# Start-up constants, inverse squaring matmuls, output-operand splitting and per-half output stores reworked in the three-layer conv and projection kernel

A Trainium2 kernel in raw Bass, reviewed for correctness before it was run.

## The reference

~~~python
import numpy as np
import jax
import jax.numpy as jnp
def _softmax(x, axis=-1):
    return jax.nn.softmax(x, axis=axis)
def _gelu(x):
    return jax.nn.gelu(x, approximate=True)
def _silu(x):
    return jax.nn.silu(x)
def _sigmoid(x):
    return jax.nn.sigmoid(x)
def _layernorm(x, axis=-1, eps=1e-5):
    m = jnp.mean(x, axis=axis, keepdims=True)
    v = jnp.var(x, axis=axis, keepdims=True)
    return (x - m) / jnp.sqrt(v + eps)
def _scatter_add(tgt, idx, src, axis=0):
    return tgt.at[idx].add(src)
def _segment_sum(src, seg, n):
    return jax.ops.segment_sum(src, seg, n)
kernel_name = 'mk_conv_seq_d1_conv_nchw256_1ffa40'
def setup_inputs(seed: int = 0):
    np.random.seed(seed)
    _w = jnp.asarray
    def _rec_inputs():
        import jax
        import jax.numpy as jnp
        _gk = jax.random.key(seed)
        x = -7.109e-05 + 0.9999 * jax.random.normal(jax.random.fold_in(_gk, 1), (16, 256, 128, 128), jnp.float32)
        return x
    x = _rec_inputs()
    def _L0_conv_setup():
        import jax, jax.numpy as jnp
        import numpy as np
        B, C, H, W, K = (16, 256, 128, 128, 64)
        BN_EPS = 1e-05
        L1_EPS = 1e-06
        def _conv1x1(x, w, b):
            return jnp.einsum('bchw,kc->bkhw', x, w) + b[None, :, None, None]
        def _bn_lrelu(x, g, be, m, v):
            scale = g / jnp.sqrt(v + BN_EPS)
            x = (x - m[None, :, None, None]) * scale[None, :, None, None] + be[None, :, None, None]
            return jnp.where(x > 0, x, 0.1 * x)
        key = jax.random.key(seed)
        ks = jax.random.split(key, 24)
        d = {}
        d['x'] = jax.random.normal(ks[0], (B, C, H, W), jnp.float32)
        d['w0'] = jax.random.normal(ks[1], (K, C), jnp.float32) * 0.05
        d['b0'] = jax.random.normal(ks[2], (K,), jnp.float32) * 0.01
        d['g0'] = 1.0 + 0.1 * jax.random.normal(ks[3], (K,), jnp.float32)
        d['be0'] = jax.random.normal(ks[4], (K,), jnp.float32) * 0.01
        d['m0'] = jax.random.normal(ks[5], (K,), jnp.float32) * 0.1
        d['v0'] = 0.5 + jax.random.uniform(ks[6], (K,), jnp.float32)
        d['w1'] = jax.random.normal(ks[7], (K, K), jnp.float32) * 0.1
        d['b1'] = jax.random.normal(ks[8], (K,), jnp.float32) * 0.01
        d['g1'] = 1.0 + 0.1 * jax.random.normal(ks[9], (K,), jnp.float32)
        d['be1'] = jax.random.normal(ks[10], (K,), jnp.float32) * 0.01
        d['m1'] = jax.random.normal(ks[11], (K,), jnp.float32) * 0.1
        d['v1'] = 0.5 + jax.random.uniform(ks[12], (K,), jnp.float32)
        d['w2'] = jax.random.normal(ks[13], (K, K), jnp.float32) * 0.1
        d['b2'] = jax.random.normal(ks[14], (K,), jnp.float32) * 0.01
        d['g2'] = 1.0 + 0.1 * jax.random.normal(ks[15], (K,), jnp.float32)
        d['be2'] = jax.random.normal(ks[16], (K,), jnp.float32) * 0.01
        d['m2'] = jax.random.normal(ks[17], (K,), jnp.float32) * 0.1
        d['v2'] = 0.5 + jax.random.uniform(ks[18], (K,), jnp.float32)
        return d
    _L0_conv_all = _L0_conv_setup()
    _L0_conv_in = {k: v for k, v in _L0_conv_all.items() if k in ('w0', 'b0', 'g0', 'be0', 'm0', 'v0', 'w1', 'b1', 'g1', 'be1', 'm1', 'v1', 'w2', 'b2', 'g2', 'be2', 'm2', 'v2', )}
    del _L0_conv_all
    return {
        "x": x,
        "L0_conv_w0": _L0_conv_in["w0"],
        "L0_conv_b0": _L0_conv_in["b0"],
        "L0_conv_g0": _L0_conv_in["g0"],
        "L0_conv_be0": _L0_conv_in["be0"],
        "L0_conv_m0": _L0_conv_in["m0"],
        "L0_conv_v0": _L0_conv_in["v0"],
        "L0_conv_w1": _L0_conv_in["w1"],
        "L0_conv_b1": _L0_conv_in["b1"],
        "L0_conv_g1": _L0_conv_in["g1"],
        "L0_conv_be1": _L0_conv_in["be1"],
        "L0_conv_m1": _L0_conv_in["m1"],
        "L0_conv_v1": _L0_conv_in["v1"],
        "L0_conv_w2": _L0_conv_in["w2"],
        "L0_conv_b2": _L0_conv_in["b2"],
        "L0_conv_g2": _L0_conv_in["g2"],
        "L0_conv_be2": _L0_conv_in["be2"],
        "L0_conv_m2": _L0_conv_in["m2"],
        "L0_conv_v2": _L0_conv_in["v2"],
    }
def reference(x, L0_conv_w0, L0_conv_b0, L0_conv_g0, L0_conv_be0, L0_conv_m0, L0_conv_v0, L0_conv_w1, L0_conv_b1, L0_conv_g1, L0_conv_be1, L0_conv_m1, L0_conv_v1, L0_conv_w2, L0_conv_b2, L0_conv_g2, L0_conv_be2, L0_conv_m2, L0_conv_v2):
    import jax
    import jax.numpy as jnp
    def _L0_conv_ref(x, w0, b0, g0, be0, m0, v0, w1, b1, g1, be1, m1, v1, w2, b2, g2, be2, m2, v2):
        import jax, jax.numpy as jnp
        import numpy as np
        B, C, H, W, K = (16, 256, 128, 128, 64)
        BN_EPS = 1e-05
        L1_EPS = 1e-06
        def _conv1x1(x, w, b):
            return jnp.einsum('bchw,kc->bkhw', x, w) + b[None, :, None, None]
        def _bn_lrelu(x, g, be, m, v):
            scale = g / jnp.sqrt(v + BN_EPS)
            x = (x - m[None, :, None, None]) * scale[None, :, None, None] + be[None, :, None, None]
            return jnp.where(x > 0, x, 0.1 * x)
        residual = _bn_lrelu(_conv1x1(x, w0, b0), g0, be0, m0, v0)
        out = _bn_lrelu(_conv1x1(residual, w1, b1), g1, be1, m1, v1)
        out = _bn_lrelu(_conv1x1(out, w2, b2), g2, be2, m2, v2)
        sub = out + residual
        b_, c_, h_, w_ = x.shape
        hw = h_ * w_
        Vt = sub.reshape(b_, K, hw)
        Vt = Vt / (L1_EPS + jnp.sum(jnp.abs(Vt), axis=2, keepdims=True))
        mat = jnp.einsum('bkn,bjn->bkj', Vt, Vt)
        mat_inv = jnp.linalg.inv(mat)
        proj = jnp.einsum('bkj,bjn->bkn', mat_inv, Vt)
        xf = x.reshape(b_, c_, hw)
        pf = jnp.einsum('bkn,bcn->bkc', proj, xf)
        out = jnp.einsum('bkn,bkc->bcn', Vt, pf)
        return out.reshape(b_, c_, h_, w_)
    def _gn(v, G=32, eps=1e-5):
        B_, C_, H_, W_ = v.shape
        g = v.reshape(B_, G, C_ // G, H_, W_)
        m = jnp.mean(g, axis=(2, 3, 4), keepdims=True)
        s = jnp.var(g, axis=(2, 3, 4), keepdims=True)
        return ((g - m) / jnp.sqrt(s + eps)).reshape(v.shape)
    def _ln_c(v, eps=1e-6):
        m = jnp.mean(v, axis=1, keepdims=True)
        s = jnp.var(v, axis=1, keepdims=True)
        return (v - m) / jnp.sqrt(s + eps)
    def _ln_t(v, eps=1e-5):
        m = jnp.mean(v, axis=-1, keepdims=True)
        s = jnp.var(v, axis=-1, keepdims=True)
        return (v - m) / jnp.sqrt(s + eps)
    def _to_tokens(v):
        B_, C_, H_, W_ = v.shape
        return v.reshape(B_, C_, H_ * W_).transpose(0, 2, 1)
    def _from_tokens(t, like):
        B_, C_, H_, W_ = like.shape
        return t.transpose(0, 2, 1).reshape(B_, C_, H_, W_)
    x = _L0_conv_ref(x, L0_conv_w0, L0_conv_b0, L0_conv_g0, L0_conv_be0, L0_conv_m0, L0_conv_v0, L0_conv_w1, L0_conv_b1, L0_conv_g1, L0_conv_be1, L0_conv_m1, L0_conv_v1, L0_conv_w2, L0_conv_b2, L0_conv_g2, L0_conv_be2, L0_conv_m2, L0_conv_v2)
    return x
_drawn_inputs = setup_inputs
def setup_inputs(seed=0):
    import zlib
    import numpy as np
    out = dict(_drawn_inputs(seed))
    spreads = {}
    factors = {'L0_conv_b0': 7.321,
     'L0_conv_be0': 7.379,
     'L0_conv_b1': 8.0,
     'L0_conv_be1': 8.0,
     'L0_conv_b2': 7.833,
     'L0_conv_g2': 3.878,
     'L0_conv_be2': 7.045,
     'L0_conv_v2': 2.887}
    for name, (base, spread) in spreads.items():
        noise = np.random.default_rng([zlib.crc32(name.encode()), seed]).standard_normal(out[name].shape)
        drawn = base * np.exp(spread * noise) if base else spread * noise
        out[name] = jnp.asarray(drawn.astype(out[name].dtype))
    for name, factor in factors.items():
        out[name] = (out[name] * factor).astype(out[name].dtype)
    return out
~~~

## The kernel before

This version passed the check below.

~~~python
from contextlib import ExitStack
import concourse.bass as bass
from concourse import mybir
F32 = mybir.dt.float32
F32R = mybir.dt.float32r
ACT = mybir.ActivationFunctionType
ALU = mybir.AluOpType
AX = mybir.AxisListType
P = 128
BN_EPS = 1e-5
L1_EPS = 1e-6
SLOPE = 0.1
SUM_HALVES, TURN_GRAM, TURN_SCALED, FIRST_POWER = 0, 1, 2, 3
POWERS = 24
FIRST_FIX = FIRST_POWER + POWERS
FIXES = 3
PROJECT = FIRST_FIX + 2 * FIXES
SLOTS = PROJECT + 1
CHAIN = 8
def projection_kernel(nc, x, layers, out):
    B, C, H, W = x.shape
    K = layers[0]["w"].shape[0]
    N = H * W
    HALF = N // 2
    CH = 512
    STEPS = HALF // CH
    UNITS = STEPS // 2
    CT = C // P
    Q = CH // P
    GW = C + K
    assert K == 64 and CT == 2 and UNITS == 8 and Q == 4
    x_view = x.rearrange("b (ct c) h w -> b c ct (h w)", ct=CT)
    out_view = out.rearrange("b (ct c) h w -> b c ct (h w)", ct=CT)
    with ExitStack() as ctx:
        def sb(name, shape, dt=F32):
            return ctx.enter_context(nc.sbuf_tensor(name, shape, dt))
        def sem(name):
            return ctx.enter_context(nc.semaphore(name))
        ident = sb("ident", [P, P])
        fold = sb("fold", [P, K])
        spread = sb("spread", [P, P])
        minus_half = sb("minus_half", [P, 3])
        vecs = sb("vecs", [P, 5, 3])
        bn_scale = sb("bn_scale", [P, 3])
        bn_bias = sb("bn_bias", [P, 3])
        bn_tmp = sb("bn_tmp", [P, 2, 3])
        w0 = sb("w0", [K, C])
        w12 = sb("w12", [P, 2, P])
        w0T = sb("w0T", [P, CT, K])
        w12T = sb("w12T", [P, 2, P])
        xs = sb("xs", [P, 2, CT, 2, CH])
        y = sb("y", [P, 3, CH])
        r = sb("r", [P, 2, CH])
        o1 = sb("o1", [P, CH])
        o2 = sb("o2", [P, 2, CH])
        s_now = sb("s_now", [P, 2, CH])
        s_all = sb("s_all", [P, 2 * STEPS * CH])
        abs_out = sb("abs_out", [P, CH])
        l1_parts = sb("l1_parts", [P, 2 * STEPS])
        turned = sb("turned", [P, 2, Q, 2, GW])
        gram_s = sb("gram_s", [P, GW + 2])
        gram = sb("gram", [K, GW + 2])
        l1e = sb("l1e", [K, 1])
        d = sb("d", [K, 1])
        row_sums = sb("row_sums", [K, 1])
        e = sb("e", [K, 1])
        de = sb("de", [K, 1])
        amat = sb("amat", [K, K])
        square = sb("square", [P, K])
        scaled = sb("scaled", [P, K])
        powers = sb("powers", [P, 2, 2 * K])
        target = sb("target", [P, C])
        proj = sb("proj", [P, C])
        proj_hi = sb("proj_hi", [P, C], F32R)
        proj_lo = sb("proj_lo", [P, C], F32R)
        s_split = sb("s_split", [P, 2, 2, CH], F32R)
        out_s = sb("out_s", [P, 2, CT, 2, CH])
        gram_ps = ctx.enter_context(nc.psum_tensor("gram_ps", [P, CH], F32))
        conv_ps = ctx.enter_context(nc.psum_tensor("conv_ps", [P, 2, CH], F32))
        turn_ps = ctx.enter_context(nc.psum_tensor("turn_ps", [P, 2, CH], F32))
        out_ps = ctx.enter_context(nc.psum_tensor("out_ps", [P, 2, CH], F32))
        inv_ps = ctx.enter_context(nc.psum_tensor("inv_ps", [P, CH], F32))
        weights_loaded = sem("weights_loaded")
        vecs_loaded = sem("vecs_loaded")
        w12_zeroed = sem("w12_zeroed")
        ident_zeroed = sem("ident_zeroed")
        ident_ready = sem("ident_ready")
        var_ready = sem("var_ready")
        root_ready = sem("root_ready")
        const_step = sem("const_step")
        const_ready = sem("const_ready")
        weights_turned = sem("weights_turned")
        weights_ready = sem("weights_ready")
        x_loaded = [sem("x_loaded0"), sem("x_loaded1")]
        conv_ready = [sem(f"conv{i}_ready") for i in range(3)]
        y_ready = [sem(f"y{i}_ready") for i in range(3)]
        act_ready = [sem(f"act{i}_ready") for i in range(3)]
        s_ready = sem("s_ready")
        s_kept = sem("s_kept")
        abs_done = sem("abs_done")
        x_turned = sem("x_turned")
        x_evac_dve = sem("x_evac_dve")
        x_evac_act = sem("x_evac_act")
        s_turned = sem("s_turned")
        s_evac = sem("s_evac")
        gram_done = sem("gram_done")
        gram_saved = sem("gram_saved")
        inv_operand = sem("inv_operand")
        inv_product = sem("inv_product")
        inv_step = sem("inv_step")
        rows_summed = sem("rows_summed")
        rows_rooted = sem("rows_rooted")
        proj_ready = sem("proj_ready")
        proj_spread = sem("proj_spread")
        proj_hi_ready = sem("proj_hi_ready")
        proj_split = sem("proj_split")
        split_hi = sem("split_hi")
        split_done = sem("split_done")
        out_ready = [sem("out_ready0"), sem("out_ready1")]
        out_evac = [sem("out_evac0"), sem("out_evac1")]
        out_stored = [sem("out_stored0"), sem("out_stored1")]
        block = ctx.enter_context(nc.Block())
        def wait(eng, s, value):
            if not isinstance(value, int) or value > 0:
                eng.wait_ge(s, value)
        def run(eng, unit):
            unit(0, 0, "first", True, False, False)
            with eng.Fori(1, UNITS) as u:
                unit(0, u, "mid", True, False, False)
            image(eng, unit, 1, True, True, False)
            image(eng, unit, 2, True, True, True)
            with eng.Fori(3, B) as b:
                image(eng, unit, b, True, True, True)
            image(eng, unit, B, False, True, True)
            image(eng, unit, B + 1, False, False, True)
        def image(eng, unit, b, feats, inv, outs):
            unit(b, 0, "first", feats, inv, outs)
            with eng.Fori(1, UNITS - 1) as u:
                unit(b, u, "mid", feats, inv, outs)
            unit(b, UNITS - 1, "last", feats, inv, outs)
        def slots_of(kind, u, s):
            if kind == "first":
                return {1: SUM_HALVES, 2: TURN_GRAM, 3: TURN_SCALED} if s else {}
            if kind == "mid":
                at = FIRST_POWER + 4 * (u - 1) + 2 * s
                return {1: at, 3: at + 1}
            at = FIRST_FIX + 4 * s
            return {place: at + place for place in range(4) if at + place < SLOTS}
        def turns_last(b, kind, s, feats):
            first = kind == "first" and s == 0
            return (feats or first and isinstance(b, int) and b == B) and not (
                first and isinstance(b, int) and b == 0)
        @block.sync
        def _(sp):
            def pixels(view, g, s):
                return view[g // UNITS, :, :, bass.ds((2 * (g % UNITS) + s) * 2 * CH, 2 * CH)]
            def load(g, s):
                wait(sp, x_turned, 4 * (2 * g + s - 1))
                sp.dma_start(xs[:, s].rearrange("p ct h n -> p ct (h n)"), pixels(x_view, g, s)
                             ).then_inc(x_loaded[s], 16)
            def store(g, s):
                for bank in range(2):
                    wait(sp, out_evac[bank], 2 * (2 * g + s) + 2)
                sp.dma_start(pixels(out_view, g, s),
                             out_s[:, s].rearrange("p ct h n -> p ct (h n)")).then_inc(out_stored[s], 16)
            lag = 2 * UNITS + 1
            load(0, 0)
            load(0, 1)
            with sp.Fori(1, lag) as g:
                load(g, 0)
                load(g, 1)
            with sp.Fori(lag, B * UNITS) as g:
                store(g - lag, 0)
                load(g, 0)
                store(g - lag, 1)
                load(g, 1)
            with sp.Fori(B * UNITS - lag, B * UNITS) as g:
                store(g, 0)
                store(g, 1)
            sp.wait_ge(out_stored[0], 16 * B * UNITS)
            sp.wait_ge(out_stored[1], 16 * B * UNITS)
        @block.gpsimd
        def _(pool):
            nc.gpsimd.memset(ident[:], 0.0).then_inc(ident_zeroed, 1)
            nc.gpsimd.memset(minus_half[:], -0.5).then_inc(ident_zeroed, 1)
            pool.wait_ge(ident_zeroed, 2)
            nc.gpsimd.affine_select(out=ident[:], in_=ident[:], compare_op=ALU.not_equal, fill=1.0,
                                    base=0, pattern=[[-1, P]], channel_multiplier=1
                                    ).then_inc(ident_ready, 1)
            pool.wait_ge(var_ready, 1)
            nc.gpsimd.tensor_tensor(bn_tmp[:, 1], bn_tmp[:, 0], minus_half[:], ALU.pow
                                    ).then_inc(root_ready, 1)
            def unit(b, u, kind, feats, inv, outs):
                for s in range(2):
                    t = 2 * (b * UNITS + u) + s
                    if inv and kind == "first" and s == 1:
                        pool.wait_ge(rows_summed, b)
                        nc.gpsimd.tensor_tensor(e[:], row_sums[:], minus_half[0:K, 0:1], ALU.pow
                                                ).then_inc(rows_rooted, 1)
                    if feats:
                        pool.wait_ge(act_ready[2], t + 1)
                        if outs:
                            pool.wait_ge(split_done, t - 2 * STEPS + 1)
                        nc.gpsimd.tensor_tensor(s_all[:, bass.ds((t % (2 * STEPS)) * CH, CH)], r[:, s],
                                                o2[:, s], ALU.add).then_inc(s_kept, 1)
            run(pool, unit)
        @block.tensor
        def _(pe):
            pe.wait_ge(ident_ready, 1)
            pe.wait_ge(weights_loaded, 16 * 5)
            for ct in range(CT):
                nc.tensor.transpose(conv_ps[:, 0, ct * K:(ct + 1) * K], w0[:, ct * P:(ct + 1) * P],
                                    ident[0:K, 0:K])
            for i in range(2):
                last = nc.tensor.transpose(conv_ps[:, 1, i * P:(i + 1) * P], w12[:, i], ident[:])
            last.then_inc(weights_turned, 1)
            pe.wait_ge(weights_ready, 1)
            pe.wait_ge(const_ready, 1)
            def inverse_slot(b, slot, n):
                pe.wait_ge(inv_operand, (b - 1) * SLOTS + n + 1)
                if slot == "halves":
                    mm = nc.tensor.matmul(inv_ps[0:K, 0:GW + 2], fold[:], gram_s[:], start=True, stop=True)
                elif slot == "turn":
                    mm = nc.tensor.matmul(inv_ps[0:K, 0:K], square[:], ident[:, 0:K], start=True, stop=True)
                elif slot in (0, 1):
                    mm = nc.tensor.matmul(inv_ps[0:K, 0:2 * K], powers[:, slot, 0:K], powers[:, slot],
                                          start=True, stop=True)
                elif slot == "test":
                    mm = nc.tensor.matmul(inv_ps[0:K, 0:K], scaled[:], powers[:, 0, K:2 * K],
                                          start=True, stop=True)
                elif slot == "fix":
                    mm = nc.tensor.matmul(inv_ps[0:K, 0:K], powers[:, 0, K:2 * K], square[:],
                                          start=True, stop=True)
                else:
                    mm = nc.tensor.matmul(inv_ps[0:K, 0:C], powers[:, 0, K:2 * K], target[:],
                                          start=True, stop=True)
                mm.then_inc(inv_product, 1)
            def unit(b, u, kind, feats, inv, outs):
                for s in range(2):
                    t = 2 * (b * UNITS + u) + s
                    tc = t - 2 * STEPS
                    prev = turns_last(b, kind, s, feats)
                    slots = slots_of(kind, u, s) if inv else {}
                    def conv0():
                        pe.wait_ge(x_loaded[s], 16 * (b * UNITS + u + 1))
                        wait(pe, y_ready[1], t)
                        for ct in range(CT):
                            for h in range(2):
                                mm = nc.tensor.matmul(conv_ps[h * K:(h + 1) * K, 0, :], w0T[:, ct],
                                                      xs[:, s, ct, h], start=(ct == 0), stop=(ct == CT - 1))
                        mm.then_inc(conv_ready[0], 1)
                    def conv1():
                        pe.wait_ge(act_ready[0], t + 1)
                        nc.tensor.matmul(conv_ps[:, 0, :], w12T[:, 0], r[:, s], start=True, stop=True
                                         ).then_inc(conv_ready[1], 1)
                    def conv2():
                        pe.wait_ge(act_ready[1], t + 1)
                        wait(pe, s_evac, t)
                        nc.tensor.matmul(conv_ps[:, 1, :], w12T[:, 1], o1[:], start=True, stop=True
                                         ).then_inc(conv_ready[2], 1)
                    def turn_x(q):
                        if q == 0:
                            wait(pe, x_evac_act, t)
                        elif q == 1:
                            wait(pe, x_evac_dve, 3 * t)
                        else:
                            pe.wait_ge(x_evac_dve, 3 * t + q - 1)
                        for h in range(2):
                            for ct in range(CT):
                                mm = nc.tensor.transpose(turn_ps[:, q % 2, (h * CT + ct) * P:(h * CT + ct + 1) * P],
                                                         xs[:, s, ct, h, q * P:(q + 1) * P], ident[:])
                        mm.then_inc(x_turned, 1)
                    def turn_s():
                        pe.wait_ge(s_ready, t)
                        for q in range(Q):
                            mm = nc.tensor.transpose(conv_ps[:, 1, q * P:(q + 1) * P],
                                                     s_now[:, 1 - s, q * P:(q + 1) * P], ident[:])
                        mm.then_inc(s_turned, 1)
                    def gram_of(q):
                        if q == 0:
                            pe.wait_ge(s_evac, t)
                            pe.wait_ge(x_evac_dve, 3 * t)
                            pe.wait_ge(x_evac_act, t)
                        first = kind == "first" and s == 1 and q == 0
                        last = kind == "first" and s == 0 and q == Q - 1
                        if first:
                            wait(pe, gram_saved, b)
                        for h in range(2):
                            mm = nc.tensor.matmul(gram_ps[h * K:(h + 1) * K, 0:GW],
                                                  turned[:, 1 - s, q, h, C:GW], turned[:, 1 - s, q, h, :],
                                                  start=first, stop=last)
                        if q == Q - 1:
                            mm.then_inc(gram_done, 1)
                    def output(k):
                        h, ct = k // CT, k % CT
                        if k == 0:
                            pe.wait_ge(split_done, tc + 1)
                            if kind == "first" and s == 0:
                                pe.wait_ge(proj_split, b - 1)
                        wait(pe, out_evac[k % 2], 2 * tc + k // 2)
                        nc.tensor.matmul(out_ps[:, k % 2, :], proj_hi[:, ct * P:(ct + 1) * P],
                                         s_split[:, s, h], start=True, stop=False)
                        mm = nc.tensor.matmul(out_ps[:, k % 2, :], proj_lo[:, ct * P:(ct + 1) * P],
                                              s_split[:, s, h], start=False, stop=True)
                        mm.then_inc(out_ready[s], 1)
                    def inverse(place):
                        if place in slots:
                            n = slots[place]
                            if kind == "mid":
                                what = 0 if place == 1 else 1
                            elif n == PROJECT:
                                what = "project"
                            elif n >= FIRST_FIX:
                                what = ("test", "fix")[(n - FIRST_FIX) % 2]
                            else:
                                what = "halves" if n == SUM_HALVES else "turn"
                            inverse_slot(b, what, n)
                    if outs and kind == "first" and s == 0:
                        pe.wait_ge(proj_ready, b - 1)
                        nc.tensor.matmul(inv_ps[:, 0:C], spread[:], proj[:], start=True, stop=True
                                         ).then_inc(proj_spread, 1)
                    if feats:
                        conv0()
                        turn_x(0)
                    if outs:
                        output(0)
                    if prev:
                        turn_s()
                    inverse(0)
                    if feats:
                        turn_x(1)
                    if outs:
                        output(1)
                    if feats:
                        conv1()
                    inverse(1)
                    if prev:
                        gram_of(0)
                    if feats:
                        turn_x(2)
                    if prev:
                        gram_of(1)
                    if outs:
                        output(2)
                    if feats:
                        conv2()
                    inverse(2)
                    if prev:
                        gram_of(2)
                    if outs:
                        output(3)
                    if feats:
                        turn_x(3)
                    if prev:
                        gram_of(3)
                    inverse(3)
            run(pe, unit)
        @block.scalar
        def _(act):
            act.wait_ge(w12_zeroed, 1)
            act.dma_start(w0[:], layers[0]["w"]).then_inc(weights_loaded, 16)
            for i in range(2):
                for h in range(2):
                    act.dma_start(w12[h * K:(h + 1) * K, i, h * K:(h + 1) * K],
                                  layers[1 + i]["w"]).then_inc(weights_loaded, 16)
            for i in range(3):
                for j, name in enumerate(("b", "g", "be", "m", "v")):
                    for h in range(2):
                        act.dma_start(vecs[h * K:(h + 1) * K, j, i:i + 1],
                                      layers[i][name].rearrange("(k a) -> k a", a=1)
                                      ).then_inc(vecs_loaded, 16)
            act.wait_ge(const_ready, 1)
            def unit(b, u, kind, feats, inv, outs):
                for s in range(2):
                    g = b * UNITS + u
                    t = 2 * g + s
                    tc = t - 2 * STEPS
                    prev = turns_last(b, kind, s, feats)
                    def normalise(i):
                        act.wait_ge(conv_ready[i], t + 1)
                        wait(act, act_ready[i], t)
                        nc.scalar.activation(y[:, i], conv_ps[:, i // 2, :], ACT.Identity,
                                             bias=bn_bias[:, i:i + 1], scale=bn_scale[:, i:i + 1]
                                             ).then_inc(y_ready[i], 1)
                    def evac_output(k):
                        h, ct = k // CT, k % CT
                        act.wait_ge(out_ready[s], 4 * (g - 2 * UNITS) + k + 1)
                        if k == 0:
                            wait(act, out_stored[s], 16 * (g - 2 * UNITS))
                        nc.scalar.activation(out_s[:, s, ct, h], out_ps[:, k % 2, :], ACT.Copy
                                             ).then_inc(out_evac[k % 2], 1)
                    if feats:
                        normalise(0)
                    if outs:
                        evac_output(0)
                    if prev:
                        act.wait_ge(s_turned, t)
                        nc.scalar.activation(
                            turned[:, 1 - s].rearrange("p q h c -> p (q h) c")[:, :, C:GW],
                            conv_ps[:, 1, :].rearrange("p (a k) -> p a k", k=K), ACT.Copy
                        ).then_inc(s_evac, 1)
                    if outs:
                        evac_output(1)
                    if feats:
                        normalise(1)
                        act.wait_ge(x_turned, 4 * t + 3)
                        wait(act, gram_done, t - 1)
                        nc.scalar.activation(turned[:, s, 2, :, 0:C],
                                             turn_ps[:, 0, :].rearrange("p (h c) -> p h c", h=2), ACT.Copy
                                             ).then_inc(x_evac_act, 1)
                    if outs:
                        evac_output(2)
                    if feats:
                        normalise(2)
                    if outs:
                        evac_output(3)
                    if feats:
                        act.wait_ge(s_ready, t + 1)
                        nc.scalar.activation(abs_out[:], s_now[:, s], ACT.Abs,
                                             accum_out=l1_parts[:, bass.ds(t % (2 * STEPS), 1)]
                                             ).then_inc(abs_done, 1)
            run(act, unit)
        @block.vector
        def _(dve):
            nc.vector.memset(w12[:], 0.0).then_inc(w12_zeroed, 1)
            for zeroed in (spread, gram_s, square, scaled, powers, target, proj):
                nc.vector.memset(zeroed[:], 0.0)
            nc.vector.memset(bn_tmp[:], 0.0).then_inc(const_step, 1)
            dve.wait_ge(const_step, 1)
            dve.wait_ge(vecs_loaded, 16 * 30)
            nc.vector.tensor_scalar(bn_tmp[:, 0], vecs[:, 4], BN_EPS, None, ALU.add).then_inc(var_ready, 1)
            dve.wait_ge(root_ready, 1)
            nc.vector.tensor_tensor(bn_scale[:], vecs[:, 1], bn_tmp[:, 1], ALU.mult).then_inc(const_step, 1)
            nc.vector.tensor_tensor(bn_bias[:], vecs[:, 0], vecs[:, 3], ALU.subtract).then_inc(const_step, 1)
            dve.wait_ge(const_step, 3)
            nc.vector.tensor_tensor(bn_bias[:], bn_bias[:], bn_scale[:], ALU.mult).then_inc(const_step, 1)
            dve.wait_ge(const_step, 4)
            nc.vector.tensor_tensor(bn_bias[:], bn_bias[:], vecs[:, 2], ALU.add).then_inc(const_step, 1)
            dve.wait_ge(ident_ready, 1)
            nc.vector.tensor_tensor(fold[:], ident[:, 0:K], ident[:, K:P], ALU.add).then_inc(const_step, 1)
            nc.vector.tensor_copy(spread[0:K, 0:K], ident[0:K, 0:K]).then_inc(const_step, 1)
            nc.vector.tensor_copy(spread[0:K, K:P], ident[0:K, 0:K]).then_inc(const_step, 1)
            dve.wait_ge(const_step, 8)
            dve.wait_ge(weights_turned, 1)
            nc.vector.tensor_copy(w0T[:], conv_ps[:, 0, 0:CT * K].rearrange("p (c k) -> p c k", c=CT)
                                  ).then_inc(const_step, 1)
            nc.vector.tensor_copy(w12T[:], conv_ps[:, 1, 0:2 * P].rearrange("p (c k) -> p c k", c=2)
                                  ).then_inc(weights_ready, 1)
            dve.wait_ge(const_step, 9)
            dve.wait_ge(weights_ready, 1)
            nc.vector.memset(l1_parts[:], 0.0).then_inc(const_ready, 1)
            def take_in(b, slot, n):
                base = (b - 1) * CHAIN
                dve.wait_ge(inv_product, (b - 1) * SLOTS + n + 1)
                if slot == "halves":
                    nc.vector.tensor_copy(gram[:], inv_ps[0:K, 0:GW + 2]).then_inc(inv_step, 1)
                    dve.wait_ge(inv_step, base + 1)
                    nc.vector.tensor_scalar(l1e[:], gram[:, GW:GW + 1], L1_EPS, None, ALU.add
                                            ).then_inc(inv_step, 1)
                    dve.wait_ge(inv_step, base + 2)
                    nc.vector.reciprocal(d[:], l1e[:]).then_inc(inv_step, 1)
                    dve.wait_ge(inv_step, base + 3)
                    nc.vector.tensor_scalar(square[0:K], gram[:, C:GW], d[:], None, ALU.mult
                                            ).then_inc(inv_operand, 1)
                elif slot == "turn_gram":
                    nc.vector.tensor_scalar(amat[:], inv_ps[0:K, 0:K], d[:], None, ALU.mult
                                            ).then_inc(inv_step, 1)
                    dve.wait_ge(inv_step, base + 4)
                    nc.vector.tensor_reduce(row_sums[:], amat[:], AX.X, ALU.add, apply_absolute_value=True
                                            ).then_inc(rows_summed, 1)
                    dve.wait_ge(rows_rooted, b)
                    nc.vector.tensor_tensor(de[:], d[:], e[:], ALU.mult).then_inc(inv_step, 1)
                    nc.vector.tensor_scalar(square[0:K], amat[:], e[:], None, ALU.mult
                                            ).then_inc(inv_operand, 1)
                elif slot == "turn_scaled":
                    nc.vector.tensor_scalar(scaled[0:K], inv_ps[0:K, 0:K], e[:], None, ALU.mult
                                            ).then_inc(inv_step, 1)
                    nc.vector.tensor_copy(powers[0:K, 0, K:2 * K], ident[0:K, 0:K]).then_inc(inv_step, 1)
                    dve.wait_ge(inv_step, base + 7)
                    nc.vector.tensor_scalar(target[0:K], gram[:, 0:C], de[:], None, ALU.mult
                                            ).then_inc(inv_step, 1)
                    dve.wait_ge(inv_step, base + 8)
                    nc.vector.scalar_tensor_tensor(out=powers[0:K, 0, 0:K], in0=scaled[0:K], scalar=-1.0,
                                                   in1=ident[0:K, 0:K], op0=ALU.mult, op1=ALU.add
                                                   ).then_inc(inv_operand, 1)
                elif slot in (0, 1):
                    nc.vector.tensor_tensor(powers[0:K, 1 - slot, K:2 * K], inv_ps[0:K, K:2 * K],
                                            powers[0:K, slot, K:2 * K], ALU.add)
                    nc.vector.tensor_copy(powers[0:K, 1 - slot, 0:K], inv_ps[0:K, 0:K]
                                          ).then_inc(inv_operand, 1)
                elif slot == "test":
                    nc.vector.scalar_tensor_tensor(out=square[0:K], in0=inv_ps[0:K, 0:K], scalar=-1.0,
                                                   in1=ident[0:K, 0:K], op0=ALU.mult, op1=ALU.add
                                                   ).then_inc(inv_operand, 1)
                elif slot == "fix":
                    nc.vector.tensor_tensor(powers[0:K, 0, K:2 * K], inv_ps[0:K, 0:K],
                                            powers[0:K, 0, K:2 * K], ALU.add).then_inc(inv_operand, 1)
                else:
                    nc.vector.tensor_scalar(proj[0:K], inv_ps[0:K, 0:C], de[:], None, ALU.mult
                                            ).then_inc(proj_ready, 1)
            def unit(b, u, kind, feats, inv, outs):
                for s in range(2):
                    g = b * UNITS + u
                    t = 2 * g + s
                    tc = t - 2 * STEPS
                    slots = slots_of(kind, u, s) if inv else {}
                    def inverse(place):
                        if place in slots:
                            n = slots[place]
                            if kind == "mid":
                                what = 0 if place == 1 else 1
                            elif n == PROJECT:
                                what = "project"
                            elif n >= FIRST_FIX:
                                what = ("test", "fix")[(n - FIRST_FIX) % 2]
                            else:
                                what = {SUM_HALVES: "halves", TURN_GRAM: "turn_gram",
                                        TURN_SCALED: "turn_scaled"}[n]
                            take_in(b, what, n)
                    def evac_x(q):
                        dve.wait_ge(x_turned, 4 * t + q + 1)
                        if q == 0:
                            wait(dve, gram_done, t - 1)
                        nc.vector.tensor_copy(turned[:, s, q, :, 0:C],
                                              turn_ps[:, q % 2, :].rearrange("p (h c) -> p h c", h=2)
                                              ).then_inc(x_evac_dve, 1)
                    def leaky(i, dst):
                        dve.wait_ge(y_ready[i], t + 1)
                        nc.vector.scalar_tensor_tensor(out=dst, in0=y[:, i], scalar=SLOPE, in1=y[:, i],
                                                       op0=ALU.mult, op1=ALU.max).then_inc(act_ready[i], 1)
                    if outs and kind == "first" and s == 0:
                        dve.wait_ge(proj_spread, b - 1)
                        wait(dve, out_ready[1], 4 * UNITS * (b - 2))
                        nc.vector.tensor_copy(proj_hi[:], inv_ps[:, 0:C]).then_inc(proj_hi_ready, 1)
                        dve.wait_ge(proj_hi_ready, b - 1)
                        nc.vector.tensor_tensor(proj_lo[:], inv_ps[:, 0:C], proj_hi[:].bitcast(F32),
                                                ALU.subtract).then_inc(proj_split, 1)
                    if outs:
                        wait(dve, out_ready[s], 4 * (g - 2 * UNITS))
                        dve.wait_ge(s_kept, tc + 1)
                        place = bass.ds((t % (2 * STEPS)) * CH, CH)
                        for h in range(2):
                            nc.vector.tensor_copy(s_split[h * K:(h + 1) * K, s, h],
                                                  s_all[h * K:(h + 1) * K, place]).then_inc(split_hi, 1)
                        for h in range(2):
                            o = 1 - h
                            if h == 0:
                                dve.wait_ge(split_hi, 2 * tc + 2)
                            low = nc.vector.tensor_tensor(
                                s_split[o * K:(o + 1) * K, s, h], s_all[h * K:(h + 1) * K, place],
                                s_split[h * K:(h + 1) * K, s, h].bitcast(F32), ALU.subtract)
                        low.then_inc(split_done, 1)
                    if feats:
                        evac_x(0)
                        wait(dve, conv_ready[1], t - 1)
                        wait(dve, s_kept, t - 1)
                        leaky(0, r[:, s])
                    inverse(0)
                    if feats:
                        evac_x(1)
                    inverse(1)
                    if feats:
                        wait(dve, conv_ready[2], t)
                        leaky(1, o1[:])
                    inverse(2)
                    if feats:
                        leaky(2, o2[:, s])
                        dve.wait_ge(act_ready[2], t + 1)
                        wait(dve, s_turned, t - 1)
                        wait(dve, abs_done, t - 1)
                        nc.vector.tensor_tensor(s_now[:, s], r[:, s], o2[:, s], ALU.add
                                                ).then_inc(s_ready, 1)
                        evac_x(3)
                    inverse(3)
                    if inv and kind == "first" and s == 0:
                        dve.wait_ge(gram_done, STEPS * b)
                        nc.vector.tensor_copy(gram_s[:, 0:GW], gram_ps[:, 0:GW]).then_inc(gram_saved, 1)
                        dve.wait_ge(abs_done, STEPS * b)
                        nc.vector.tensor_reduce(
                            gram_s[:, GW:GW + 1], l1_parts[:, bass.ds(((b + 1) % 2) * STEPS, STEPS)],
                            AX.X, ALU.add).then_inc(inv_operand, 1)
            run(dve, unit)
_VECS = ("w", "b", "g", "be", "m", "v")
def kernel(**inputs):
    import numpy as _np
    import concourse.bacc as _bacc
    from concourse import mybir as _mybir
    from concourse.bass_utils import run_bass_kernel_spmd as _run
    nc = _bacc.Bacc("TRN2", target_bir_lowering=False, num_devices=1)
    arrays, aps = {}, {}
    for name in ["x"] + [f"L0_conv_{v}{i}" for i in range(3) for v in _VECS]:
        a = _np.ascontiguousarray(inputs[name])
        arrays[f"in_{name}"] = a
        aps[name] = nc.dram_tensor(f"in_{name}", a.shape, _mybir.dt.from_np(a.dtype), kind="ExternalInput").ap()
    out = nc.dram_tensor("out", arrays["in_x"].shape, _mybir.dt.float32, kind="ExternalOutput").ap()
    layers = [{v: aps[f"L0_conv_{v}{i}"] for v in _VECS} for i in range(3)]
    projection_kernel(nc, aps["x"], layers, out)
    r = _run(nc, [arrays], core_ids=[0])
    return r.results[0]["out"]
~~~

## The change

The change shortens start-up by loading the fifteen batch-norm vectors as contiguous rows from two queues. It doubles those rows and turns them into per-partition columns with one transpose, in place of thirty column loads. In the steady loop each squaring step of the inverse becomes two matmuls on separate column halves of the array, and the hi/lo split for the next output step is made one step ahead. The output buffer is reordered so that each half of a step is stored as soon as its two channel tiles have left PSUM.

~~~diff
--- before.py
+++ after.py
@@ -39,8 +39,9 @@
         ident = sb("ident", [P, P])
         fold = sb("fold", [P, K])
         spread = sb("spread", [P, P])
         minus_half = sb("minus_half", [P, 3])
+        vec_rows = sb("vec_rows", [15, P])
         vecs = sb("vecs", [P, 5, 3])
         bn_scale = sb("bn_scale", [P, 3])
         bn_bias = sb("bn_bias", [P, 3])
         bn_tmp = sb("bn_tmp", [P, 2, 3])
@@ -73,16 +74,18 @@
         proj = sb("proj", [P, C])
         proj_hi = sb("proj_hi", [P, C], F32R)
         proj_lo = sb("proj_lo", [P, C], F32R)
         s_split = sb("s_split", [P, 2, 2, CH], F32R)
-        out_s = sb("out_s", [P, 2, CT, 2, CH])
+        out_s = sb("out_s", [P, 2, 2, CT, CH])
         gram_ps = ctx.enter_context(nc.psum_tensor("gram_ps", [P, CH], F32))
         conv_ps = ctx.enter_context(nc.psum_tensor("conv_ps", [P, 2, CH], F32))
         turn_ps = ctx.enter_context(nc.psum_tensor("turn_ps", [P, 2, CH], F32))
         out_ps = ctx.enter_context(nc.psum_tensor("out_ps", [P, 2, CH], F32))
         inv_ps = ctx.enter_context(nc.psum_tensor("inv_ps", [P, CH], F32))
         weights_loaded = sem("weights_loaded")
         vecs_loaded = sem("vecs_loaded")
+        rows_doubled = sem("rows_doubled")
+        vecs_turned = sem("vecs_turned")
         w12_zeroed = sem("w12_zeroed")
         ident_zeroed = sem("ident_zeroed")
         ident_ready = sem("ident_ready")
         var_ready = sem("var_ready")
@@ -117,9 +120,9 @@
         split_hi = sem("split_hi")
         split_done = sem("split_done")
         out_ready = [sem("out_ready0"), sem("out_ready1")]
         out_evac = [sem("out_evac0"), sem("out_evac1")]
-        out_stored = [sem("out_stored0"), sem("out_stored1")]
+        out_stored = [[sem(f"out_stored{s}{h}") for h in range(2)] for s in range(2)]
         block = ctx.enter_context(nc.Block())
         def wait(eng, s, value):
             if not isinstance(value, int) or value > 0:
                 eng.wait_ge(s, value)
@@ -149,23 +152,33 @@
         def turns_last(b, kind, s, feats):
             first = kind == "first" and s == 0
             return (feats or first and isinstance(b, int) and b == B) and not (
                 first and isinstance(b, int) and b == 0)
+        def splits_next(b, kind, s, outs):
+            last = kind == "last" and s == 1
+            return (outs or last and isinstance(b, int) and b == 1) and not (
+                last and isinstance(b, int) and b == B + 1)
+        def load_vec(eng, n):
+            name, i = ("b", "g", "be", "m", "v")[n // 3], n % 3
+            eng.dma_start(vec_rows[n:n + 1, 0:K], layers[i][name].rearrange("(a k) -> a k", a=1)
+                          ).then_inc(vecs_loaded, 16)
         @block.sync
         def _(sp):
-            def pixels(view, g, s):
-                return view[g // UNITS, :, :, bass.ds((2 * (g % UNITS) + s) * 2 * CH, 2 * CH)]
             def load(g, s):
                 wait(sp, x_turned, 4 * (2 * g + s - 1))
-                sp.dma_start(xs[:, s].rearrange("p ct h n -> p ct (h n)"), pixels(x_view, g, s)
+                sp.dma_start(xs[:, s].rearrange("p ct h n -> p ct (h n)"),
+                             x_view[g // UNITS, :, :, bass.ds((2 * (g % UNITS) + s) * 2 * CH, 2 * CH)]
                              ).then_inc(x_loaded[s], 16)
             def store(g, s):
-                for bank in range(2):
-                    wait(sp, out_evac[bank], 2 * (2 * g + s) + 2)
-                sp.dma_start(pixels(out_view, g, s),
-                             out_s[:, s].rearrange("p ct h n -> p ct (h n)")).then_inc(out_stored[s], 16)
+                for h in range(2):
+                    for ct in range(CT):
+                        sp.wait_ge(out_evac[ct], 2 * (2 * g + s) + h + 1)
+                    sp.dma_start(out_view[g // UNITS, :, :, bass.ds((4 * (g % UNITS) + 2 * s + h) * CH, CH)],
+                                 out_s[:, s, h]).then_inc(out_stored[s][h], 16)
             lag = 2 * UNITS + 1
             load(0, 0)
+            for n in range(8, 15):
+                load_vec(sp, n)
             load(0, 1)
             with sp.Fori(1, lag) as g:
                 load(g, 0)
                 load(g, 1)
@@ -176,10 +189,11 @@
                 load(g, 1)
             with sp.Fori(B * UNITS - lag, B * UNITS) as g:
                 store(g, 0)
                 store(g, 1)
-            sp.wait_ge(out_stored[0], 16 * B * UNITS)
-            sp.wait_ge(out_stored[1], 16 * B * UNITS)
+            for s in range(2):
+                for h in range(2):
+                    sp.wait_ge(out_stored[s][h], 16 * B * UNITS)
         @block.gpsimd
         def _(pool):
             nc.gpsimd.memset(ident[:], 0.0).then_inc(ident_zeroed, 1)
             nc.gpsimd.memset(minus_half[:], -0.5).then_inc(ident_zeroed, 1)
@@ -213,19 +227,22 @@
                                     ident[0:K, 0:K])
             for i in range(2):
                 last = nc.tensor.transpose(conv_ps[:, 1, i * P:(i + 1) * P], w12[:, i], ident[:])
             last.then_inc(weights_turned, 1)
+            pe.wait_ge(rows_doubled, 1)
+            nc.tensor.transpose(out_ps[:, 0, 0:15], vec_rows[:], ident[0:15, 0:15]).then_inc(vecs_turned, 1)
             pe.wait_ge(weights_ready, 1)
-            pe.wait_ge(const_ready, 1)
             def inverse_slot(b, slot, n):
                 pe.wait_ge(inv_operand, (b - 1) * SLOTS + n + 1)
                 if slot == "halves":
                     mm = nc.tensor.matmul(inv_ps[0:K, 0:GW + 2], fold[:], gram_s[:], start=True, stop=True)
                 elif slot == "turn":
                     mm = nc.tensor.matmul(inv_ps[0:K, 0:K], square[:], ident[:, 0:K], start=True, stop=True)
                 elif slot in (0, 1):
-                    mm = nc.tensor.matmul(inv_ps[0:K, 0:2 * K], powers[:, slot, 0:K], powers[:, slot],
-                                          start=True, stop=True)
+                    for half in range(2):
+                        mm = nc.tensor.matmul(inv_ps[half * K:(half + 1) * K, 0:K], powers[:, slot, 0:K],
+                                              powers[:, slot, half * K:(half + 1) * K],
+                                              start=True, stop=True)
                 elif slot == "test":
                     mm = nc.tensor.matmul(inv_ps[0:K, 0:K], scaled[:], powers[:, 0, K:2 * K],
                                           start=True, stop=True)
                 elif slot == "fix":
@@ -362,14 +379,10 @@
             for i in range(2):
                 for h in range(2):
                     act.dma_start(w12[h * K:(h + 1) * K, i, h * K:(h + 1) * K],
                                   layers[1 + i]["w"]).then_inc(weights_loaded, 16)
-            for i in range(3):
-                for j, name in enumerate(("b", "g", "be", "m", "v")):
-                    for h in range(2):
-                        act.dma_start(vecs[h * K:(h + 1) * K, j, i:i + 1],
-                                      layers[i][name].rearrange("(k a) -> k a", a=1)
-                                      ).then_inc(vecs_loaded, 16)
+            for n in range(8):
+                load_vec(act, n)
             act.wait_ge(const_ready, 1)
             def unit(b, u, kind, feats, inv, outs):
                 for s in range(2):
                     g = b * UNITS + u
@@ -384,11 +397,11 @@
                                              ).then_inc(y_ready[i], 1)
                     def evac_output(k):
                         h, ct = k // CT, k % CT
                         act.wait_ge(out_ready[s], 4 * (g - 2 * UNITS) + k + 1)
-                        if k == 0:
-                            wait(act, out_stored[s], 16 * (g - 2 * UNITS))
-                        nc.scalar.activation(out_s[:, s, ct, h], out_ps[:, k % 2, :], ACT.Copy
+                        if ct == 0:
+                            wait(act, out_stored[s][h], 16 * (g - 2 * UNITS))
+                        nc.scalar.activation(out_s[:, s, h, ct], out_ps[:, k % 2, :], ACT.Copy
                                              ).then_inc(out_evac[k % 2], 1)
                     if feats:
                         normalise(0)
                     if outs:
@@ -421,35 +434,33 @@
                                              ).then_inc(abs_done, 1)
             run(act, unit)
         @block.vector
         def _(dve):
+            def step(instruction, n):
+                instruction.then_inc(const_step, 1)
+                dve.wait_ge(const_step, n)
             nc.vector.memset(w12[:], 0.0).then_inc(w12_zeroed, 1)
-            for zeroed in (spread, gram_s, square, scaled, powers, target, proj):
-                nc.vector.memset(zeroed[:], 0.0)
-            nc.vector.memset(bn_tmp[:], 0.0).then_inc(const_step, 1)
-            dve.wait_ge(const_step, 1)
-            dve.wait_ge(vecs_loaded, 16 * 30)
+            for zeroed in (spread, gram_s, square, scaled, powers, target, proj, l1_parts):
+                last = nc.vector.memset(zeroed[:], 0.0)
+            step(last, 1)
+            dve.wait_ge(ident_ready, 1)
+            nc.vector.tensor_tensor(fold[:], ident[:, 0:K], ident[:, K:P], ALU.add)
+            for half in range(2):
+                nc.vector.tensor_copy(spread[0:K, half * K:(half + 1) * K], ident[0:K, 0:K])
+            dve.wait_ge(weights_turned, 1)
+            nc.vector.tensor_copy(w0T[:], conv_ps[:, 0, 0:CT * K].rearrange("p (c k) -> p c k", c=CT))
+            nc.vector.tensor_copy(w12T[:], conv_ps[:, 1, 0:2 * P].rearrange("p (c k) -> p c k", c=2)
+                                  ).then_inc(weights_ready, 1)
+            dve.wait_ge(vecs_loaded, 16 * 15)
+            nc.vector.tensor_copy(vec_rows[:, K:P], vec_rows[:, 0:K]).then_inc(rows_doubled, 1)
+            dve.wait_ge(vecs_turned, 1)
+            step(nc.vector.tensor_copy(vecs[:], out_ps[:, 0, 0:15].rearrange("p (a i) -> p a i", i=3)), 2)
             nc.vector.tensor_scalar(bn_tmp[:, 0], vecs[:, 4], BN_EPS, None, ALU.add).then_inc(var_ready, 1)
             dve.wait_ge(root_ready, 1)
-            nc.vector.tensor_tensor(bn_scale[:], vecs[:, 1], bn_tmp[:, 1], ALU.mult).then_inc(const_step, 1)
-            nc.vector.tensor_tensor(bn_bias[:], vecs[:, 0], vecs[:, 3], ALU.subtract).then_inc(const_step, 1)
-            dve.wait_ge(const_step, 3)
-            nc.vector.tensor_tensor(bn_bias[:], bn_bias[:], bn_scale[:], ALU.mult).then_inc(const_step, 1)
-            dve.wait_ge(const_step, 4)
-            nc.vector.tensor_tensor(bn_bias[:], bn_bias[:], vecs[:, 2], ALU.add).then_inc(const_step, 1)
-            dve.wait_ge(ident_ready, 1)
-            nc.vector.tensor_tensor(fold[:], ident[:, 0:K], ident[:, K:P], ALU.add).then_inc(const_step, 1)
-            nc.vector.tensor_copy(spread[0:K, 0:K], ident[0:K, 0:K]).then_inc(const_step, 1)
-            nc.vector.tensor_copy(spread[0:K, K:P], ident[0:K, 0:K]).then_inc(const_step, 1)
-            dve.wait_ge(const_step, 8)
-            dve.wait_ge(weights_turned, 1)
-            nc.vector.tensor_copy(w0T[:], conv_ps[:, 0, 0:CT * K].rearrange("p (c k) -> p c k", c=CT)
-                                  ).then_inc(const_step, 1)
-            nc.vector.tensor_copy(w12T[:], conv_ps[:, 1, 0:2 * P].rearrange("p (c k) -> p c k", c=2)
-                                  ).then_inc(weights_ready, 1)
-            dve.wait_ge(const_step, 9)
-            dve.wait_ge(weights_ready, 1)
-            nc.vector.memset(l1_parts[:], 0.0).then_inc(const_ready, 1)
+            nc.vector.tensor_tensor(bn_scale[:], vecs[:, 1], bn_tmp[:, 1], ALU.mult)
+            step(nc.vector.tensor_tensor(bn_bias[:], vecs[:, 0], vecs[:, 3], ALU.subtract), 3)
+            step(nc.vector.tensor_tensor(bn_bias[:], bn_bias[:], bn_scale[:], ALU.mult), 4)
+            nc.vector.tensor_tensor(bn_bias[:], bn_bias[:], vecs[:, 2], ALU.add).then_inc(const_ready, 1)
             def take_in(b, slot, n):
                 base = (b - 1) * CHAIN
                 dve.wait_ge(inv_product, (b - 1) * SLOTS + n + 1)
                 if slot == "halves":
@@ -483,9 +494,9 @@
                     nc.vector.scalar_tensor_tensor(out=powers[0:K, 0, 0:K], in0=scaled[0:K], scalar=-1.0,
                                                    in1=ident[0:K, 0:K], op0=ALU.mult, op1=ALU.add
                                                    ).then_inc(inv_operand, 1)
                 elif slot in (0, 1):
-                    nc.vector.tensor_tensor(powers[0:K, 1 - slot, K:2 * K], inv_ps[0:K, K:2 * K],
+                    nc.vector.tensor_tensor(powers[0:K, 1 - slot, K:2 * K], inv_ps[K:2 * K, 0:K],
                                             powers[0:K, slot, K:2 * K], ALU.add)
                     nc.vector.tensor_copy(powers[0:K, 1 - slot, 0:K], inv_ps[0:K, 0:K]
                                           ).then_inc(inv_operand, 1)
                 elif slot == "test":
@@ -523,8 +534,22 @@
                             wait(dve, gram_done, t - 1)
                         nc.vector.tensor_copy(turned[:, s, q, :, 0:C],
                                               turn_ps[:, q % 2, :].rearrange("p (h c) -> p h c", h=2)
                                               ).then_inc(x_evac_dve, 1)
+                    def split_next():
+                        o = 1 - s
+                        wait(dve, out_ready[o], 4 * (g - 2 * UNITS + s))
+                        dve.wait_ge(s_kept, tc + 2)
+                        place = bass.ds(((t + 1) % (2 * STEPS)) * CH, CH)
+                        for h in range(2):
+                            nc.vector.tensor_copy(s_split[h * K:(h + 1) * K, o, h],
+                                                  s_all[h * K:(h + 1) * K, place]).then_inc(split_hi, 1)
+                        dve.wait_ge(split_hi, 2 * tc + 4)
+                        for h in range(2):
+                            low = nc.vector.tensor_tensor(
+                                s_split[(1 - h) * K:(2 - h) * K, o, h], s_all[h * K:(h + 1) * K, place],
+                                s_split[h * K:(h + 1) * K, o, h].bitcast(F32), ALU.subtract)
+                        low.then_inc(split_done, 1)
                     def leaky(i, dst):
                         dve.wait_ge(y_ready[i], t + 1)
                         nc.vector.scalar_tensor_tensor(out=dst, in0=y[:, i], scalar=SLOPE, in1=y[:, i],
                                                        op0=ALU.mult, op1=ALU.max).then_inc(act_ready[i], 1)
@@ -534,23 +559,8 @@
                         nc.vector.tensor_copy(proj_hi[:], inv_ps[:, 0:C]).then_inc(proj_hi_ready, 1)
                         dve.wait_ge(proj_hi_ready, b - 1)
                         nc.vector.tensor_tensor(proj_lo[:], inv_ps[:, 0:C], proj_hi[:].bitcast(F32),
                                                 ALU.subtract).then_inc(proj_split, 1)
-                    if outs:
-                        wait(dve, out_ready[s], 4 * (g - 2 * UNITS))
-                        dve.wait_ge(s_kept, tc + 1)
-                        place = bass.ds((t % (2 * STEPS)) * CH, CH)
-                        for h in range(2):
-                            nc.vector.tensor_copy(s_split[h * K:(h + 1) * K, s, h],
-                                                  s_all[h * K:(h + 1) * K, place]).then_inc(split_hi, 1)
-                        for h in range(2):
-                            o = 1 - h
-                            if h == 0:
-                                dve.wait_ge(split_hi, 2 * tc + 2)
-                            low = nc.vector.tensor_tensor(
-                                s_split[o * K:(o + 1) * K, s, h], s_all[h * K:(h + 1) * K, place],
-                                s_split[h * K:(h + 1) * K, s, h].bitcast(F32), ALU.subtract)
-                        low.then_inc(split_done, 1)
                     if feats:
                         evac_x(0)
                         wait(dve, conv_ready[1], t - 1)
                         wait(dve, s_kept, t - 1)
@@ -561,8 +571,10 @@
                     inverse(1)
                     if feats:
                         wait(dve, conv_ready[2], t)
                         leaky(1, o1[:])
+                    if splits_next(b, kind, s, outs):
+                        split_next()
                     inverse(2)
                     if feats:
                         leaky(2, o2[:, s])
                         dve.wait_ge(act_ready[2], t + 1)
~~~

## The check

The check is the build for the chip, then a run in the instruction-level simulator with its race detector on. The run must end, and the outputs must be finite and agree with the reference within bounds. The ways it can end:

A. it passes
B. a data race: two accesses to the same memory (SBUF, PSUM or DRAM) that nothing orders, a PSUM bank conflict among them
C. a semaphore race: a wait that different increments can meet, or an increment or clear that is not ordered with a wait and can change what the wait sees
D. deadlock or hang: instructions wait on each other for ever, whether the build finds the cycle, the simulator stops, or the run times out
E. NaN or inf turns up in an output or on the way
F. wrong values: finite, but they differ from the reference by more than the check allows
G. a read of memory that was never written or still holds another tile's data, or an access out of bounds
H. the build refuses the kernel: no space, an operand or instruction that the hardware rules do not allow, or a check of the builder such as low-precision accumulation
I. the chip stops the program with an error

## The review, before the run

**Start-up vectors.** Row n of `vec_rows` holds name n//3 of layer n%3. The view `"p (a i) -> p a i", i=3` therefore gives `vecs[:, j, i]` as before.
- ACT issues 8 loads and SP issues 7. `dve.wait_ge(vecs_loaded, 16 * 15)` is the full total, so no subset of increments can meet it even though two queues feed the semaphore.
- DVE doubles the rows, PE waits on `rows_doubled`, and DVE waits on `vecs_turned`. Only the 15 written PSUM columns are read.
- `const_step` gets increments 1, 2, 3 and 4 only through `step`, which matches its waits.
- `bn_tmp` loses its memset, but each half is written before it is read (`var_ready`, `root_ready`).

**PE no longer waits on `const_ready`.** PE needs `w0T`, `w12T`, `fold`, `spread` and the zeroed tiles. All are written on DVE at or before the copy that increments `weights_ready`. The previous version already relied on a later DVE increment covering earlier DVE writes, as in the two `powers` writes under one `inv_operand`.
- Both conv banks have been read out by that point.
- `out_ps` is not written again until image 2, after `const_ready`, ACT and `act_ready`.
- `l1_parts` is zeroed before `const_ready`, which ACT waits on.

**Start-up cycle.** ACT's loads need only `w12_zeroed`, and SP's loads need nothing. No loop is found.

**Split one step ahead.** The first split must be at t=31 (b=1, last, s=1, tc=-1), and `splits_next` admits exactly that one in image 1.
- At t=31 the `out_ready` wait value is 4*(15-16+1)=0 and is skipped. `s_kept` is 1, the slot is 32%32=0, and `split_hi` is 2. PE's first output needs `split_done` 1.
- Splits run from t=31 to t=286, which is 256, equal to the 256 output steps. The last step of image B+1 is excluded.
- For reuse of `s_split[:, o]`, s=0 needs outputs through (g-1,1), which is 4*(g-16) on `out_ready[1]`. For s=1 it needs (g,0), which is 4*(g-16+1) on `out_ready[0]`. Both match the code.
- Pool overwrites slot t only after `split_done` reaches tc+1, which is still the split of that slot.
- For deadlock, the split waits on PE's outputs of step t-1. PE's output(3) there sits behind inverse(2), which needs DVE only through inverse(1) of t-1. That lies before any DVE wait in question, and `leaky(1)` precedes the split, so conv2 is fed.

**Stores.** `out_s[:, s, h]` is [P, CT, CH] and matches the DRAM slice at (4*(g%8)+2s+h)*CH.
- `out_evac[ct]` is 2t+1 after h=0 and 2t+2 after h=1, as waited.
- ACT waits `out_stored[s][h]` for 16*(g-16) at ct=0, and ct=1 follows in order. Only one DMA is in flight per semaphore.
- The final waits are 16*128 on each of four semaphores, and each gets 128 stores.

**Inverse.** The halves write `inv_ps[0:64]` and `inv_ps[64:128]`, which are different quadrants, so the two `start=True` flags do not clear each other. `conv0` and `gram_of` already use this layout. The increment is on the second matmul, and the next write waits on `inv_operand`. The product is unchanged.

**Least trusted place.** `nc.vector.tensor_tensor(powers[0:K, 1 - slot, K:2 * K], inv_ps[K:2 * K, 0:K], powers[0:K, slot, K:2 * K], ALU.add)` has a PSUM input at partition 64 and an SBUF input at partition 0. The Trainium skill's "VectorE: DVE Perf Modes" limits the start-partition refusal and the hang to two SBUF inputs in different quadrants. Here only one input is in SBUF. An output on other partitions than its inputs already occurs in the split.

**Space.** SBUF grows by 512 bytes per partition to about 165 KB. PSUM stays at 8 banks, and about 53 semaphores are used. Numerics are unchanged.

Chances: A 86%, B 4%, C 2%, D 2%, E 1%, F 1%, G 1%, H 3%, I 0%.

Forecast: A

## The result

The version passed the check.

## Which parts matter

Each of these was run through the same check:

- the change without its part at lines 425 to 487 (from `nc.vector.memset(w12[:], 0.0).then_inc(w12_zeroed, 1)`) of the kernel before: deadlocked ("DeadlockException: Deadlock detected! / simulate(): machine quiescent with 18 timeline(s) still parked — deadlock: /   core 0 I-2451: parked on SemWait { wait: SyncWait { sync_type: semaphore, id: 110, ant_name: Some("const_ready"), wait_mode: sem_ge_imm, wait_value: Some(1), wait_reg: None }, receive_overhead_ns: 4 }")
- the change without its part at lines 527 to 565 (from `def leaky(i, dst):`) of the kernel before: passed the check

## Why

The version passed, so every place below held in the simulator with its race detector on. The slips described were not run unless a run is named.

**Start-up loads.** ACT issues eight `load_vec` calls and SP seven. Each adds 16, which gives 240. `dve.wait_ge(vecs_loaded, 16 * 15)` asks for exactly that total, so no subset of the loads can meet it.

The run without the part at lines 425 to 487 bears on this agreement. It keeps the old DVE preamble, which waits `dve.wait_ge(vecs_loaded, 16 * 30)`, that is 480, while the new loads deliver 240. In DVE order that wait stands before the old increment of `const_ready`. ACT issues its loads and then reaches `act.wait_ge(const_ready, 1)`, the only remaining wait on that semaphore, so ACT waits for DVE. The printed text names `const_ready` and does not show where DVE parked. The same variant also leaves `rows_doubled` without any increment, so PE would stop there as well. The part also holds the new read of `inv_ps[K:2 * K, 0:K]`, about which this run says nothing, because it stops at start-up. The run shows that the new loads and transpose cannot be joined to the old DVE preamble.

**PE starts without `const_ready`.** The zeroed tiles, `fold`, `spread` and `w0T` are written on DVE before the copy that carries `.then_inc(weights_ready, 1)`. That copy also ends the reading of `conv_ps`. ACT, which needs `bn_scale` and `bn_bias`, still waits on `const_ready`, now carried by the last bias instruction. PE also waits on `rows_doubled` before it waits on `weights_ready`, and DVE increments `rows_doubled` later still. Had `w0T` been copied after the instruction that increments `rows_doubled`, PE could have read it too early.

**Split one step ahead.** The first output step is t=32, so a split one step ahead must make its operand at t=31. `splits_next` admits that step through `last and isinstance(b, int) and b == 1`. There tc is -1, and `split_hi` is waited for at 2, which is the number of copies issued so far. The last admitted step is t=286, which gives 256 splits for 256 outputs.

Without the exception, PE at t=32 would wait in `output(0)` for `split_done` at 1 with no split made. DVE would wait in `evac_x(1)` for a transpose that PE issues after that output, before reaching its own split, so both would park.

For reuse, `wait(dve, out_ready[o], 4 * (g - 2 * UNITS + s))` covers all four outputs of the step that last used `s_split[:, o]`. Pool overwrites a slot of `s_all` only after `split_done` counts that slot's split.

The run without the part at lines 527 to 565 passed with the old same-step split. The rest of the change therefore works with either split.

**Stores by half.** `out_evac[ct]` reaches 2t+1 after h=0 and 2t+2 after h=1, with t counted in output steps. This matches `2 * (2 * g + s) + h + 1`. Each pair (s, h) has its own `out_stored` semaphore, and ACT waits on it at ct=0 before it writes that half again. At most one store is in flight per semaphore. One semaphore for both halves could have been advanced by either store, a hazard that the Trainium skill's "DMA: Bandwidth & Descriptors" describes.

**Squaring on two halves of `inv_ps`.** The second matmul carries `inv_product`, and DVE reads the upper half first and the lower half in the copy that carries `inv_operand`. PE waits on that before its next write. The full-height reader, the `proj_hi` and `proj_lo` pair, precedes the `gram_s` reduction that releases the next inverse.

**Not settled.** No run isolates the stores, the two-half squaring or PE's dropped wait. For these the support is the two passing runs, which both contain them, and the reading of the code. Nothing shown says whether the kernel became faster.

## On a chip

The pass leaves open how the chip runs `inv_ps[K:2 * K, 0:K]` against `powers[0:K, slot, K:2 * K]`, whose inputs start in different quadrants; the Trainium skill's "VectorE: DVE Perf Modes" confines its trn2 hang condition, which rests on a rule for held instructions that it calls a model, to an earlier instruction with two SBUF tensor inputs in different quadrants, and here only one input is in SBUF. DVE increments that stand for earlier DVE instructions, such as `weights_ready` for `w0T`, rest on those finishing in order, which the code assumes and no chip run shown confirms.

## The review in hindsight

The forecast of a pass was right. The steps that decided it were the counted ones: the first split at t=31 with tc=-1, "256, equal to the 256 output steps", `out_evac[ct]` at 2t+1 and 2t+2, and fifteen loads against `16 * 15`. The left-out preamble run fits the last of these, since the old wait for 30 loads cannot be met by 15.

One reason was true but not needed. The review argued that the two squaring matmuls lie in different quadrants, so that "the two `start=True` flags do not clear each other". Each of them is a whole group with `start=True, stop=True`, and no later matmul accumulates onto `inv_ps`. Clearing bits does not touch data, so the result would hold without that argument. What mattered was the increment on the second matmul and the wait on `inv_operand`, which the review also named.

The place given least trust, the mixed-partition `tensor_tensor`, was accepted by the build and the simulator.

## What to carry to other kernels

When the number of DMAs behind a semaphore changes, recount the producers on every queue against the waited value, and change both sides together: the variant that kept the old preamble deadlocked. When work moves one step ahead, count the first and last admitted step, the wait values at the first, and the reuse of each buffer half. When one store becomes two, give each in-flight half its own semaphore.
